# A change to a kernel

A Trainium2 kernel in raw Bass. Each change is traced through the code before it is run; then its result is given, and at the end why.

## The inputs

From the reference program:

~~~python
kernel_name = 'mk_xattn_ffn_d1_seqx_r4_f7578e'
_drawn_inputs = setup_inputs
def setup_inputs(seed: int=0):
    np.random.seed(seed)
    _w = jnp.asarray
    def _rec_inputs():
        import jax
        import jax.numpy as jnp
        _rk = jax.random.key(seed)
        x = 7.22e-05 + 1 * jax.random.normal(jax.random.fold_in(_rk, 1), (4, 512, 512), jnp.float32)
        _lenS = 512 - jax.random.randint(jax.random.fold_in(_rk, 7), (4,), 0, max(1, 512 // 4) + 1, jnp.int32)
        _lenS2 = 512 - jax.random.randint(jax.random.fold_in(_rk, 8), (4,), 0, max(1, 512 // 4) + 1, jnp.int32)
        _ctx_2048P = jax.random.normal(jax.random.fold_in(_rk, 11), (4, 16, 512), jnp.float32)
        _ctx_2048c = jax.random.dirichlet(jax.random.fold_in(_rk, 511), 0.3 * jnp.ones((16,), jnp.float32), (4, 512))
        _ctx_2048t = jnp.einsum('bsk,bkd->bsd', _ctx_2048c, _ctx_2048P)
        _ctx_2048t = _ctx_2048t * jax.lax.rsqrt(jnp.mean(jnp.square(_ctx_2048t)) + 1e-12) * 0.953939
        ctx_2048 = 4.13588e-05 + 0.999923 * (_ctx_2048t + 0.3 * jax.random.normal(jax.random.fold_in(_rk, 611), (4, 512, 512), jnp.float32))
        return (x, ctx_2048)
    x, ctx_2048 = _rec_inputs()
    def _L0_xattn_setup():
        import jax, jax.numpy as jnp
        import numpy as np
        N_HEAD = 8
        ALPHA = 5.0
        EPS = 1e-12
        def _l2norm(x, axis):
            n = jnp.sqrt(jnp.sum(x * x, axis=axis, keepdims=True))
            return x / jnp.maximum(n, EPS)
        key = jax.random.key(seed)
        kq, kk, kv = jax.random.split(key, 3)
        B, D, T = (4, 256, 512)
        q = jax.random.normal(kq, (B, D, T), dtype=jnp.float32)
        k = jax.random.normal(kk, (B, D, T), dtype=jnp.float32)
        v = jax.random.normal(kv, (B, D, T), dtype=jnp.float32)
        return {'q': q, 'k': k, 'v': v}
    _L0_xattn_all = _L0_xattn_setup()
    _L0_xattn_in = {k: v for k, v in _L0_xattn_all.items() if k in ()}
    del _L0_xattn_all
    def _L0_ffn_setup():
        import jax, jax.numpy as jnp
        import numpy as np
        B, T, D, E, H = (4, 512, 512, 4, 2048)
        TOPK = 2
        CAPACITY_FACTOR = 1
        key = jax.random.key(seed)
        k0, k1, k2, k3 = jax.random.split(key, 4)
        x = jax.random.normal(k0, (B, T, D), dtype=jnp.float32)
        Wg = jax.random.normal(k1, (D, E), dtype=jnp.float32) * 0.02
        bg = jnp.zeros((E,), dtype=jnp.float32)
        W1 = jax.random.normal(k2, (E, D, H), dtype=jnp.float32) * (1.0 / np.sqrt(D))
        W2 = jax.random.normal(k3, (E, H, D), dtype=jnp.float32) * (1.0 / np.sqrt(H))
        return {'x': x, 'Wg': Wg, 'bg': bg, 'W1': W1, 'W2': W2}
    _L0_ffn_all = _L0_ffn_setup()
    _L0_ffn_in = {k: v for k, v in _L0_ffn_all.items() if k in ('Wg', 'bg', 'W1', 'W2')}
    del _L0_ffn_all
    return {'x': x, 'ctx_2048': ctx_2048, 'L0_ffn_Wg': _L0_ffn_in['Wg'], 'L0_ffn_bg': _L0_ffn_in['bg'], 'L0_ffn_W1': _L0_ffn_in['W1'], 'L0_ffn_W2': _L0_ffn_in['W2']}
def setup_inputs(seed=0):
    import zlib
    import numpy as np
    out = dict(_drawn_inputs(seed))
    spreads = {'L0_ffn_bg': (0.0, 0.1)}
    factors = {}
    for name, (base, spread) in spreads.items():
        noise = np.random.default_rng([zlib.crc32(name.encode()), seed]).standard_normal(out[name].shape)
        drawn = base * np.exp(spread * noise) if base else spread * noise
        out[name] = jnp.asarray(drawn.astype(out[name].dtype))
    for name, factor in factors.items():
        out[name] = (out[name] * factor).astype(out[name].dtype)
    return out
~~~

## The kernel

This version passes the check below. Parts that the changes do not touch are left out, as marked.

~~~python
from contextlib import ExitStack
import concourse.bass as bass
from concourse import mybir
F32 = mybir.dt.float32
F32R = mybir.dt.float32r
BF16 = mybir.dt.bfloat16
U32 = mybir.dt.uint32
ALU = mybir.AluOpType
ACT = mybir.ActivationFunctionType
AX_X = mybir.AxisListType.X
P = 128
B, S, D = 4, 512, 512
# ... lines 13 to 17 left out
N_TOK = B * S
UNITS = N_TOK // P
TT = D // P
E, H = 4, 2048
CAP = N_TOK // E
ST = CAP // P
KD = D // P
# ... lines 25 to 27 left out
RAW_BUFS, SPLIT_BUFS = 2, 4
AHEAD = 2
# ... lines 30 to 34 left out
CW = CHUNK_M * P
HALF = KD * CW
KEY_LO, KEY_RANGE, WAYS, ROUNDS = -32.0, 64.0, 32, 6
# ... lines 38 to 40 left out
SIGNS = 2 * CAP
# ... lines 42 to 44 left out
EARLY = UNITS - 4
# ... lines 46 to 59 left out
def constants():
# ... lines 61 to 69 left out
    c[:, C_PICK:C_PICK + E] = p[:, None] == WAYS * np.arange(E)[None, :]
# ... lines 71 to 76 left out
    c[:, C_OWN:C_COUNT] = p[:, None] // WAYS == np.arange(E)[None, :]
# ... lines 78 to 82 left out
def xattn_moe_kernel(nc, x, ctx_in, Wg, bg, W1, W2, consts, out):
# ... lines 84 to 87 left out
    inv_dram = nc.dram_tensor("inv_dram", (2 * D,), F32, kind="Internal").ap()
    with ExitStack() as stack:
        def sem(name):
# ... lines 91 to 102 stand in the diff
        cmp_o = keep("cmp_o", [P, UNITS, E, E])
        rank = keep("rank", [P, UNITS, E])
        margin = keep("margin", [P, UNITS, E])
        p_exp = keep("p_exp", [P, UNITS, E])
        p_sel = keep("p_sel", [P, UNITS, E])
        key = keep("key", [P, UNITS, E])
# ... lines 109 to 116 stand in the diff
        count = keep("count", [P, 1])
        enough = keep("enough", [P, 1], BF16)
        junk = keep("junk", [P, N_TOK - SIGNS], BF16)
        junk_a = keep("junk_a", [P, SIGNS], BF16)
        excess = keep("excess", [P, 1])
        rest0 = keep("rest0", [P, 1])
# ... lines 123 to 134 left out
        count0 = keep("count0", [P, 1])
# ... lines 136 to 148 left out
        prob_all = keep("prob_all", [P, E, ST])
        credit = keep("credit", [P, 1])
# ... lines 151 to 156 stand in the diff
                return phase.enter_context(nc.sbuf_tensor(name, shape, dt))
            x_all = att("x_all", [P, UNITS, D])
            c_sb = [att(f"c_sb{n}", [P, D]) for n in range(2)]
            c_sq = att("c_sq", [P, D])
            x_norm = [att(f"x_norm{n}", [P, D]) for n in range(2)]
            x_sq = att("x_sq", [P, D])
            k_hi = [att(f"k_hi{n}", [P, D], F32R) for n in range(2)]
            k_lo = [att(f"k_lo{n}", [P, D], F32R) for n in range(2)]
            q_f = att("q_f", [P, D])
            q_hi = [att(f"q_hi{n}", [P, D], F32R) for n in range(2)]
            q_lo = [att(f"q_lo{n}", [P, D], F32R) for n in range(2)]
            v_t = [att(f"v_t{n}", [P, TT, 2, DH]) for n in range(2)]
            prob = [[att(f"prob{h}{n}", [P, D]) for n in range(TT)] for h in range(2)]
            o_sb = [att(f"o_sb{n}", [P, D]) for n in range(2)]
            p_sum = att("p_sum", [P, D])
            half_sum = [[att(f"half_sum{h}{n}", [P, D]) for n in range(2)] for h in range(2)]
            few = att("few", [P, 2 * FEW])
            few_sum = att("few_sum", [P, FEW])
            few_inv = att("few_inv", [P, FEW])
            p_inv = [att(f"p_inv{n}", [P, D]) for n in range(2)]
            o_norm = att("o_norm", [P, D])
            x2n = [att(f"x2n{n}", [P, D]) for n in range(2)]
            x2n_t = att("x2n_t", [P, KD, P])
            x2n_last = att("x2n_last", [P, KD, P])
            stats = att("stats", [P, 6])
            mv = [att(f"mv{n}", [P, 2]) for n in range(2)]
            var_e = [att(f"var_e{n}", [P, 1]) for n in range(2)]
            rstd = [att(f"rstd{n}", [P, 1]) for n in range(2)]
            pad = att("pad", [P, 1])
            pad2 = att("pad2", [P, 1])
            stats2 = att("stats2", [P, 6])
            mv2 = [att(f"mv2{n}", [P, 2]) for n in range(2)]
            var2_e = [att(f"var2_e{n}", [P, 1]) for n in range(2)]
            rstd2 = [att(f"rstd2{n}", [P, 1]) for n in range(2)]
            ss = att("ss", [P, 16])
            ss_max = att("ss_max", [P, 16])
# ... lines 193 to 198 stand in the diff
            xt_hi = ffn("xt_hi", [P, 2, KD, CAP], F32R)
            xt_lo = ffn("xt_lo", [P, 2, KD, CAP], F32R)
# ... lines 201 to 204 left out
            w_hi += [ffn(f"w_hi{n}", [P, 2 * HALF], F32R) for n in range(AHEAD, SPLIT_BUFS)]
            w_lo += [ffn(f"w_lo{n}", [P, 2 * HALF], F32R) for n in range(AHEAD, SPLIT_BUFS)]
        four = stack.enter_context(nc.psum_tensor("four", [P, 4, 512], F32))
        two = [stack.enter_context(nc.psum_tensor(f"two{n}", [P, 512], F32)) for n in range(2)]
        bank_t = stack.enter_context(nc.psum_tensor("bank_t", [P, 512], F32))
        bank_m = stack.enter_context(nc.psum_tensor("bank_m", [P, 512], F32))
        s_ps, o_ps = four, two
        four_flat = four[:, :, :].rearrange("p a t -> p (a t)")
# ... lines 213 to 242 left out
        q_split = sem("q_split")
# ... lines 244 to 246 left out
        exp_done = sem("exp_done")
# ... lines 248 to 254 left out
        few_out = sem("few_out")
        inv_in = sem("inv_in")
# ... lines 257 to 264 stand in the diff
        var2_done = sem("var2_done")
        rstd2_done = sem("rstd2_done")
# ... lines 267 to 270 left out
        logit_done = sem("logit_done")
        x2_stored = sem("x2_stored")
        x2n_stored = [sem(f"x2n_stored{n}") for n in range(2)]
        step = sem("step")
        e_neg = sem("e_neg")
        margin_done = sem("margin_done")
        key_set = sem("key_set")
        key_done = sem("key_done")
        key_t = sem("key_t")
        thr_done = sem("thr_done")
        signs_done = sem("signs_done")
        enough_done = sem("enough_done")
        n_ready = sem("n_ready")
        pick_done = sem("pick_done")
# ... lines 285 to 294 left out
        raw_in = [sem(f"raw_in{n}") for n in range(RAW_BUFS)]
# ... lines 296 to 309 left out
        def number(u):
            return 2 * u[0] + u[1]
        def after(u):
            return (u[0], 1) if u[1] == 0 else (u[0] + 1, 0)
        def before(u):
            return (u[0], 0) if u[1] == 1 else (u[0] - 1, 1)
# ... lines 316 to 338 left out
        def _(sp):
            def load_x(u):
                n = number(u)
                sp.dma_start(x_all[:, bass.ds(n, 1), :],
                             x_rows[bass.ds(n * P, P), :].rearrange("p (a d) -> p a d", a=1)
                             ).then_inc(x_in[u[1]], 16)
            def load_c(u):
                sp.dma_start(c_sb[u[1]][:, :], c_rows[bass.ds(number(u) * P, P), :]).then_inc(c_in[u[1]], 16)
            def load_chunk(e, c):
                n = c % RAW_BUFS
                up, down = raw_halves(n)
                sp.dma_start(up, W1[bass.ds(e, 1), :, c * CW:(c + 1) * CW]
                             .rearrange("a (k p) c -> p (a k) c", p=P)).then_inc(raw_in[n], 16)
                sp.dma_start(down, W2[bass.ds(e, 1), c * CW:(c + 1) * CW, :]
                             .rearrange("a (m p) d -> p (a m) d", p=P)).then_inc(raw_in[n], 16)
            load_x((0, 0))
            sp.dma_start(ident, consts[:, C_IDENT:C_IDENT + P]).then_inc(ident_in, 16)
            load_c((0, 0))
            load_x((0, 1))
            load_c((0, 1))
# ... lines 359 to 368 stand in the diff
                n = number(u)
                sp.wait_ge(x2n_done, n + 1)
                sp.dma_start(x2n_dram[bass.ds(n * P, P), :], x2n[u[1]][:, :]).then_inc(x2n_stored[u[1]], 16)
            def take_few(u):
                n = number(u)
                sp.wait_ge(sum_taken, n + 1)
                for h in range(2):
                    half = slice(h * P // 2, (h + 1) * P // 2)
                    for m in range(2):
                        row = QUAD * (2 * m + h)
                        sp.dma_start(few[half, m * FEW:(m + 1) * FEW], p_sum[row:row + 1, :]).then_inc(few_in, 16)
            def spread_inverse(u):
                n = number(u)
                sp.wait_ge(few_done, n + 1)
                sp.dma_start(inv_dram.rearrange("(p j) -> p j", j=FEW), few_inv[:, :]).then_inc(few_out, 16)
                sp.wait_ge(few_out, 16 * (n + 1))
                for h in range(2):
                    sp.dma_start(p_inv[u[1]][DH * h:DH * (h + 1), :],
                                 inv_dram[D * h:D * (h + 1)].rearrange("(a d) -> a d", a=1).broadcast_to([DH, D])
                                 ).then_inc(inv_in, 16)
            def load_next_x(u):
                sp.wait_ge(x_in[u[1]], 16 * u[0])
                load_x(u)
            def load_next_c(u):
                n = number(u)
                sp.wait_ge(k_split, n - 1)
                sp.wait_ge(v_ready, n - 1)
# ... lines 396 to 402 left out
            for c in range(RAW_BUFS):
                load_chunk(0, c)
            take_few((0, 0))
# ... lines 406 to 412 stand in the diff
                if c_next is not None:
                    load_next_c(c_next)
# ... lines 415 to 423 stand in the diff
                pass_unit((h - 2, 1), 3, (h + 1, 0), (h, 1))
# ... lines 425 to 438 stand in the diff
                    if last and k >= CHUNKS:
                        break
                    sp.wait_ge(wlo_done, e * CHUNKS + c + 1)
                    load_chunk(e if k < CHUNKS else e + 1, k % CHUNKS)
            run_experts(sp, expert)
            sp.wait_ge(x2_stored, 16 * UNITS)
            for n in range(2):
                sp.wait_ge(x2n_stored[n], 16 * UNITS // 2)
            sp.wait_ge(scattered, 16 * ST * E)
        @block.gpsimd
        def _(pool):
# ... lines 450 to 465 left out
            def key_remainders(u):
                n = number(u)
                pool.wait_ge(khi_done, n + 1)
# ... lines 469 to 484 stand in the diff
                inv_sqrt(rstd2[u[1]][:, :], var2_e[u[1]][:, :], 1).then_inc(rstd2_done, 1)
            nc.gpsimd.memset(x_got[:, :, :], 0.0).then_inc(got_clear, 1)
# ... lines 487 to 497 left out
            def first_low(c, q):
                pool.wait_ge(whi_done, c + 1)
                part = slice(q * HALF // 2, (q + 1) * HALF // 2)
                low_part = nc.gpsimd.tensor_tensor(w_lo[c][:, part], raw[c][:, part], w_hi[c][:, part].bitcast(F32),
# ... lines 502 to 504 left out
            def unit(u, behind, ahead):
                n = number(u)
                if ahead and behind:
                    pool.wait_ge(xn_done, n + 3 if ahead > 1 else UNITS)
                    key_remainders(after(u))
                if ahead:
                    if behind:
                        pool.wait_ge(exp_done, TT * n)
                    key_norms(after(u))
                if ahead > 1:
# ... lines 515 to 526 stand in the diff
            for q in range(2):
                first_low(0, q)
            pool.wait_ge(key_done, 2)
            first_low(0, 2)
            for q in range(3, 8):
                pool.wait_ge(thr_done, q - 1)
                first_low(q // 4, q % 4)
            pool.wait_ge(logit_done, UNITS)
            pool.wait_ge(x2_stored, 16 * UNITS)
# ... lines 536 to 538 left out
            def gather_x(e):
                pool.wait_ge(idx_done, e + 1)
                for t in range(ST):
                    nc.gpsimd.indirect_dma_start(
                        x_got[:, t, :], None, x2n_dram,
                        bass.IndirectOffsetOnAxis(idx_all[:, e, t:t + 1], 0),
                        bounds_check=N_TOK - 1, oob_is_err=False).then_inc(x_gathered[t], 16)
            gather_x(0)
            for e in range(E):
                if e > 0:
                    pool.wait_ge(scattered, 16 * ST * e)
                for t in range(ST):
                    nc.gpsimd.indirect_dma_start(
                        o_got[:, t, :], None, out_rows,
                        bass.IndirectOffsetOnAxis(idx_all[:, e, t:t + 1], 0),
# ... lines 554 to 563 left out
        def _(act):
# ... lines 565 to 576 left out
            def take_v(u, behind):
                n = number(u)
                if behind > 1:
                    act.wait_ge(pv_done, TT * (n - 1))
                nc.scalar.activation(v_t[u[1]][:, :, :, :],
                                     bank_t[:, :].rearrange("p (t h d) -> p t h d", t=TT, h=2),
                                     ACT.Copy).then_inc(v_taken, 1)
            def round_keys(u, reused):
                n = number(u)
                act.wait_ge(c_in[u[1]], 16 * (u[0] + 1))
                if reused:
                    act.wait_ge(scores_ready, TT * (n - 1))
                nc.scalar.activation(k_hi[u[1]][:, :], c_sb[u[1]][:, :], ACT.Copy).then_inc(khi_done, 1)
            def round_queries(u):
                act.wait_ge(q_done, number(u) + 1)
                nc.scalar.activation(q_hi[u[1]][:, :], q_f[:, :], ACT.Copy).then_inc(qhi_done, 1)
            def widen_queries(u):
                act.wait_ge(rq_done, number(u) + 1)
                act.wait_ge(rq_ready, number(u))
                nc.scalar.activation(wide_q[:, :, :, :], rnorm[u[1]][:, 1, :, :].unsqueeze(3)
                                     .broadcast_to([P, TT, 2, DH]), ACT.Copy).then_inc(wq_done, 1)
            def exponentials(u, t, reused):
                g = TT * number(u) + t
                act.wait_ge(scores_ready, g + 1)
                if reused:
                    act.wait_ge(pv_done, g - TT + 1)
# ... lines 603 to 607 left out
                last.then_inc(exp_done, 1)
            def take_o(u, reused):
                n = number(u)
                act.wait_ge(pv_done, TT * (n + 1))
                if reused:
                    act.wait_ge(on_done, n - 1)
                nc.scalar.activation(o_sb[u[1]][:, :], o_ps[0][:, :], ACT.Copy).then_inc(o_taken, 1)
            def take_sums(u, reused):
# ... lines 616 to 619 left out
                nc.scalar.activation(p_sum[:, :], o_ps[1][:, :], ACT.Copy).then_inc(sum_taken, 1)
            def take_x2t(u, bank=bank_t, rows=x2n_t):
                act.wait_ge(x2t_ready, number(u) + 1)
                nc.scalar.activation(rows[:, :, :], bank[:, :].rearrange("p (k t) -> p k t", k=KD),
                                     ACT.Copy).then_inc(x2t_taken, 1)
            def split_hi(e, c):
                act.wait_ge(raw_in[c % RAW_BUFS], 32 * ((CHUNKS // RAW_BUFS) * e + c // RAW_BUFS + 1))
                nc.scalar.activation(w_hi[c % SPLIT_BUFS][:, :], raw[c % RAW_BUFS][:, :], ACT.Copy
                                     ).then_inc(whi_done, 1)
# ... lines 629 to 638 left out
            def unit(u, behind, ahead):
                if behind:
                    take_sums(before(u), behind > 1)
                if ahead:
                    square_keys(after(u), behind + 1)
                    take_v(after(u), behind + 1)
                if ahead:
                    round_queries(after(u))
                exponentials(u, 2, behind > 0)
                exponentials(u, 3, behind > 0)
                if ahead > 1:
                    square_queries(after(after(u)), True)
                if behind > 2:
                    take_x2t(before(before(before(u))))
                if ahead:
                    act.wait_ge(rk_done, number(u) + 2)
                    exponentials(after(u), 0, True)
                    exponentials(after(u), 1, True)
# ... lines 657 to 682 stand in the diff
                count_signs(r)
            for t in range(ST):
                act.wait_ge(xt_ready, t + 1)
                nc.scalar.activation(xt_hi[:, 0, :, t * P:(t + 1) * P],
                                     (bank_t, bank_m, *two)[t][:, :].rearrange("p (k t) -> p k t", k=KD),
                                     ACT.Copy).then_inc(xthi_done, 1)
            def expert(e, last):
                for m in range(MT):
# ... lines 691 to 694 left out
                    if m % CHUNK_M == 0:
                        c = m // CHUNK_M + AHEAD
                        if c < CHUNKS:
                            split_hi(e, c)
                        elif not last:
                            split_hi(e + 1, c - CHUNKS)
            run_experts(act, expert)
        @block.vector
        def _(dve):
# ... lines 704 to 708 left out
            def gather_statistics(u):
# ... lines 710 to 714 left out
                nc.vector.tensor_scalar(var_e[u[1]][:, :], mv[u[1]][:, 1:2], LN_EPS, None, ALU.add).then_inc(var_done, 1)
            def normalize(u):
                n = number(u)
                dve.wait_ge(rstd_done, n + 1)
                nc.vector.tensor_scalar(x_norm[u[1]][:, :], x_all[:, bass.ds(n, 1), :].rearrange("p a d -> p (a d)"),
                                        mv[u[1]][:, 0:1], rstd[u[1]][:, 0:1], ALU.subtract, ALU.mult).then_inc(xn_done, 1)
            def sum_query_squares(u):
                n = number(u)
                dve.wait_ge(xsq_done, n + 1)
                nc.vector.tensor_reduce(ss[:, 8:16], x_sq[:, :].rearrange("p (g d) -> p g d", d=DH), AX_X,
                                        ALU.add).then_inc(ssq_done, 1)
# ... lines 726 to 728 left out
            def sum_key_squares(u):
                n = number(u)
                dve.wait_ge(csq_done, n + 1)
                nc.vector.tensor_reduce(ss[:, 0:8], c_sq[:, :].rearrange("p (g d) -> p g d", d=DH), AX_X,
                                        ALU.add).then_inc(ssk_done, 1)
# ... lines 734 to 736 left out
            def take_logits(u, bank=bank_t):
                n = number(u)
                dve.wait_ge(logit_ready, n + 1)
                nc.vector.tensor_tensor(logits[:, bass.ds(n, 1), :].rearrange("p a e -> p (a e)"),
                                        bank[:, 0:E], bgb[:, :], ALU.add).then_inc(logit_done, 1)
            def queries(u):
                n = number(u)
                dve.wait_ge(rq_ready, n + 1)
                nc.vector.scalar_tensor_tensor(q_f[:, :], x_norm[u[1]][:, :], ALPHA, bank_m[:, :], ALU.mult, ALU.mult
                                               ).then_inc(q_done, 1)
            def query_remainders(u):
# ... lines 748 to 750 left out
                nc.vector.tensor_tensor(q_lo[u[1]][:, :], q_f[:, :], q_hi[u[1]][:, :].bitcast(F32), ALU.subtract
                                        ).then_inc(q_split, 1)
            def widen_queries(u):
                dve.wait_ge(rq_done, number(u) + 1)
                nc.vector.tensor_copy(wide_q[:, :, :, :], rnorm[u[1]][:, 1, :, :].unsqueeze(3)
                                      .broadcast_to([P, TT, 2, DH])).then_inc(wq_done, 1)
            def invert_few(u):
                n = number(u)
                dve.wait_ge(few_in, 64 * (n + 1))
                nc.vector.tensor_tensor(few_sum[:, :], few[:, 0:FEW], few[:, FEW:2 * FEW], ALU.add
                                        ).then_inc(few_added, 1)
                dve.wait_ge(few_added, n + 1)
# ... lines 763 to 769 stand in the diff
                if reused:
                    dve.wait_ge(sums_ready, number(u))
                nc.vector.tensor_tensor(half_sum[h][n][:, :], prob[h][2 * n][:, :], prob[h][2 * n + 1][:, :],
                                        ALU.add).then_inc(halves_done[h], 1)
            def residual(u, late=0):
                n = number(u)
# ... lines 776 to 796 stand in the diff
                nc.vector.memset(pad2[:, :], 0.0)
                nc.vector.bn_aggr(mv2[u[1]][:, :], stats2[:, :]).then_inc(mv2_done, 1)
                dve.wait_ge(mv2_done, n + 1)
                nc.vector.tensor_scalar(var2_e[u[1]][:, :], mv2[u[1]][:, 1:2], LN_EPS, None, ALU.add).then_inc(var2_done, 1)
            def normalize_x2(u, reused):
                n = number(u)
                xu = x_all[:, bass.ds(n, 1), :].rearrange("p a d -> p (a d)")
# ... lines 804 to 806 left out
                nc.vector.tensor_scalar(x2n[u[1]][:, :], xu, mv2[u[1]][:, 0:1], rstd2[u[1]][:, 0:1], ALU.subtract, ALU.mult
# ... lines 808 to 826 left out
            for n in range(2):
                nc.vector.tensor_copy(parts[:, :, :, n], cst[:, C_TOK + n * UNITS:C_TOK + (n + 1) * UNITS]
                                      .unsqueeze(1).broadcast_to([P, E, UNITS])).then_inc(bf_done, 1)
            statistics((1, 0))
            gather_statistics((1, 0))
            done = [0]
            def put(ins):
                done[0] += 1
                ins.then_inc(step, 1)
            def link(ins):
                put(ins)
                dve.wait_ge(step, done[0])
            def keys_of(a, b):
                four_d = [P, b - a, E, E]
                l_j = logits[:, a:b, :].unsqueeze(2).broadcast_to(four_d)
                l_i = logits[:, a:b, :].unsqueeze(3).broadcast_to(four_d)
                tie = cst[:, C_TIE:C_TIE + E * E].rearrange("p (i j) -> p i j", i=E).unsqueeze(1).broadcast_to(four_d)
                me = cst[:, C_SELF:C_SELF + E * E].rearrange("p (i j) -> p i j", i=E).unsqueeze(1).broadcast_to(four_d)
                put(nc.vector.tensor_tensor(cmp_o[:, a:b, :, :], l_j, me, ALU.add))
                others = done[0]
                put(nc.vector.tensor_tensor(cmp_b[:, a:b, :, :], l_j, l_i, ALU.is_equal))
                equal = done[0]
                put(nc.vector.tensor_tensor(cmp_a[:, a:b, :, :], l_j, l_i, ALU.is_gt))
                dve.wait_ge(step, others)
                put(nc.vector.tensor_reduce(other[:, a:b, :], cmp_o[:, a:b, :, :], AX_X, ALU.max))
                others = done[0]
                dve.wait_ge(step, equal)
                put(nc.vector.tensor_tensor(cmp_b[:, a:b, :, :], cmp_b[:, a:b, :, :], tie, ALU.mult))
                equal = done[0]
                dve.wait_ge(step, others)
                put(nc.vector.tensor_tensor(margin[:, a:b, :], logits[:, a:b, :], other[:, a:b, :], ALU.subtract))
                others = done[0]
                dve.wait_ge(step, equal)
                put(nc.vector.tensor_tensor(cmp_a[:, a:b, :, :], cmp_a[:, a:b, :, :], cmp_b[:, a:b, :, :], ALU.add))
                equal = done[0]
                dve.wait_ge(step, others)
                nc.vector.tensor_scalar(clamped[:, a:b, :], margin[:, a:b, :], KEY_MAX, KEY_MIN,
                                        ALU.min, ALU.max).then_inc(margin_done, 1)
                dve.wait_ge(step, equal)
                put(nc.vector.tensor_reduce(rank[:, a:b, :], cmp_a[:, a:b, :, :], AX_X, ALU.add))
                equal = done[0]
                dve.wait_ge(margin_done, 1 if a == 0 else 2)
                put(nc.vector.tensor_scalar(squeezed[:, a:b, :], clamped[:, a:b, :], 1.0 / KEY_SQUEEZE,
                                            KEY_BEND / KEY_SQUEEZE - KEY_BEND, ALU.mult, ALU.add))
                others = done[0]
                dve.wait_ge(step, equal)
                put(nc.vector.tensor_scalar(key_b[:, a:b, :], rank[:, a:b, :], 1.5, KEY_OUT, ALU.is_ge, ALU.mult))
                dve.wait_ge(step, others)
                link(nc.vector.tensor_tensor(bent[:, a:b, :], clamped[:, a:b, :], squeezed[:, a:b, :], ALU.max))
                nc.vector.tensor_tensor(key[:, a:b, :], bent[:, a:b, :], key_b[:, a:b, :], ALU.add
                                        ).then_inc(key_set, 1)
            def unit(u, behind, ahead):
                if ahead:
                    queries(after(u))
                if ahead > 1:
                    normalize(after(after(u)))
                if ahead > 2:
                    statistics(after(after(after(u))))
                if ahead:
                    query_remainders(after(u))
                if behind > 2 and ahead:
                    normalize_x2(before(before(before(u))), behind > 4)
                if ahead:
                    sum_key_squares(after(u))
                if ahead > 2:
                    gather_statistics(after(after(after(u))))
                for h in range(2):
# ... lines 894 to 913 stand in the diff
            width = KEY_RANGE / WAYS
            put(nc.vector.memset(low[:, :], KEY_LO))
# ... lines 916 to 943 stand in the diff
                final = r == ROUNDS - 1
                if r == 0:
                    dve.wait_ge(key_t, 2)
                    link(nc.vector.tensor_scalar(junk[:, early - SIGNS:], four_flat[:, early:], thr[:, 0:1], None,
                                                 ALU.is_ge, ALU.add, accum_out=count[:, :]))
                else:
                    dve.wait_ge(thr_done, r + 1)
                    link(nc.vector.tensor_scalar(junk[:, :], four_flat[:, SIGNS:], thr[:, 0:1], None,
                                                 ALU.is_ge, ALU.add, accum_out=count[:, :]))
                dve.wait_ge(signs_done, r + 1)
                if final:
                    link(nc.vector.scalar_tensor_tensor(enough_f[:, :], count[:, :], 2.0, excess[:, :],
                                                        ALU.mult, ALU.is_ge))
                    nc.vector.tensor_scalar(enough_e[:, :], cst[:, C_OWN:C_OWN + E], enough_f[:, 0:1], None, ALU.mult
                                            ).then_inc(enough_done, 1)
                    dve.wait_ge(t_ready, 1)
                    put(nc.vector.tensor_copy(low_e[:, :], bank_t[:, 0:E]))
                    put(nc.vector.tensor_scalar(next_e[:, :], bank_t[:, 0:E], width, None, ALU.add))
                else:
                    nc.vector.scalar_tensor_tensor(enough[:, :], count[:, :], 2.0, (excess if r else rest0)[:, :],
                                                   ALU.mult, ALU.is_ge).then_inc(enough_done, 1)
# ... lines 965 to 979 left out
                dve.wait_ge(step, done[0])
# ... lines 981 to 987 left out
                elif r < ROUNDS - 2:
                    nc.vector.scalar_tensor_tensor(thr[:, :], n_enough, width, thr_base[:, :],
                                                   ALU.mult, ALU.add).then_inc(thr_done, 1)
# ... lines 991 to 993 left out
                else:
# ... lines 995 to 997 left out
                    nc.vector.tensor_scalar(thr[:, :], cst[:, C_KVEC:C_KVEC + 1], width, low[:, 0:1],
                                            ALU.mult, ALU.add).then_inc(thr_done, 1)
# ... lines 1000 to 1028 left out
            def one_hot(e, a, b):
                shape = [P, b - a, P]
                nc.vector.tensor_tensor(onehot[:, a:b, :],
                                        cst[:, C_COUNT:C_COUNT + P].unsqueeze(1).broadcast_to(shape),
                                        s_lo[:, bass.ds(e, 1), a:b].rearrange("p a t -> p (a t)").unsqueeze(2)
                                        .broadcast_to(shape), ALU.is_equal).then_inc(oh_done, 1)
# ... lines 1035 to 1042 left out
            def slots_of(e, bank):
# ... lines 1044 to 1046 left out
                nc.vector.tensor_scalar(idx_all[:, e, :], row[:, 0, :], NO_TOKEN, None, ALU.add).then_inc(idx_done, 1)
                nc.vector.tensor_reduce(prob_all[:, e, :], got[:, :, 2:PAY], AX_X, ALU.add).then_inc(prob_done, 1)
            def next_slots(e, bank):
                got = bank[:, 0:ST * PAY].rearrange("p (s c) -> p s c", c=PAY)
                dve.wait_ge(found_ready, e + 1)
                nc.vector.tensor_reduce(prob_all[:, bass.ds(e, 1), :].rearrange("p a s -> p (a s)"), got[:, :, 2:PAY],
                                        AX_X, ALU.add).then_inc(prob_done, 1)
                nc.vector.tensor_reduce(row[:, 1, :], got[:, :, 0:2], AX_X, ALU.add).then_inc(row_done, 1)
                dve.wait_ge(row_done, e)
                nc.vector.tensor_scalar(idx_all[:, bass.ds(e, 1), :].rearrange("p a s -> p (a s)"), row[:, 1, :],
                                        NO_TOKEN, None, ALU.add).then_inc(idx_done, 1)
# ... lines 1058 to 1085 left out
            dve.wait_ge(wlo_done, AHEAD)
            nc.vector.memset(credit[:, :], 0.0).then_inc(y_done, ST)
            def expert(e, last):
# ... lines 1089 to 1108 left out
                for t in range(ST):
                    dve.wait_ge(acc_ready, ST * e + t + 1)
                    nc.vector.scalar_tensor_tensor(o_got[:, t, :], acc_ps[:, t, :], prob_all[:, bass.ds(e, 1), t],
                                                   o_got[:, t, :], ALU.mult, ALU.add).then_inc(y_done, 1)
            run_experts(dve, expert)
        @block.tensor
        def _(pe):
# ... lines 1116 to 1132 left out
            def scores(u, t, reused):
                if reused:
                    pe.wait_ge(exp_done, TT * number(u) + t - 1)
# ... lines 1136 to 1143 left out
            def weighted_values(u, t, reused=False):
                pe.wait_ge(exp_done, TT * number(u) + t + 1)
                if reused:
                    pe.wait_ge(o_taken, number(u))
# ... lines 1148 to 1178 left out
            def router_logits(u, bank=bank_t, rows=x2n_t):
                pe.wait_ge(x2t_taken, number(u) + 1)
                for k in range(KD):
                    last = nc.tensor.matmul(bank[:, 0:E], rows[:, k, :], wg[:, k, :],
                                            start=(k == 0), stop=(k == KD - 1))
                last.then_inc(logit_ready, 1)
            def idle_products(n):
                for _ in range(n):
                    nc.tensor.matmul(four[:, 3, :], idle_in[:, 0:P], idle_in[:, :], start=True, stop=True)
# ... lines 1188 to 1197 left out
            pe.wait_ge(q_split, 1)
# ... lines 1199 to 1202 left out
            def unit(u, behind, ahead):
# ... lines 1204 to 1207 left out
                if ahead:
                    if behind > 3:
                        pe.wait_ge(logit_done, n - 3)
# ... lines 1211 to 1217 left out
                weighted_values(u, 0, behind > 0)
                weighted_values(u, 1)
                if ahead > 1:
                    pe.wait_ge(q_done, n + 2)
                    transpose_queries(after(after(u)))
                if behind > 2:
                    if ahead:
                        pe.wait_ge(v_taken, n + 2)
                    else:
                        pe.wait_ge(logit_done, n - 3)
                    transpose_x2(before(before(before(u))))
                if ahead:
                    pe.wait_ge(q_split, n + 2)
# ... lines 1231 to 1233 left out
                    if behind > 2:
                        router_logits(before(before(before(u))))
                    weighted_values(u, 2)
                    weighted_values(u, 3)
# ... lines 1238 to 1247 stand in the diff
                pe.wait_ge(key_done, part)
                for t in range(a, b):
# ... lines 1250 to 1268 stand in the diff
                if r == ROUNDS - 1:
                    pe.wait_ge(pick_done, 1)
                    nc.tensor.matmul(bank_t[:, 0:E], cst[:, C_ONES:C_ONES + P], lowpick[:, :], start=True, stop=True
                                     ).then_inc(t_ready, 1)
                    pe.wait_ge(enough_done, r + 1)
                    nc.tensor.matmul(bank_m[:, 0:E], ones_b[:, :], enough_e[:, :], start=True, stop=True
                                     ).then_inc(n_ready, 1)
                else:
                    pe.wait_ge(enough_done, r + 1)
                    nc.tensor.matmul(bank_m[:, 0:1], block_b[:, :], enough[:, :], start=True, stop=True
# ... lines 1279 to 1285 left out
            idle_products(9)
# ... lines 1287 to 1377 left out
~~~

## The check

Each version is built for the chip and then run in the instruction-level simulator with its race detector on. The run must end, and the outputs must be finite and agree with the reference within bounds. A version can fail by a data race, a semaphore race, a deadlock, NaN or inf, wrong values, a read of memory that it has not written, or a refusal by the build. The simulator fills memory that was never written with NaN and refuses most reads of bytes that still belong to an earlier tile.

## Change 1, to the kernel above

~~~diff
--- before.py
+++ after.py
@@ -91,12 +91,12 @@
             return stack.enter_context(nc.semaphore(name))
         def keep(name, shape, dt=F32):
             return stack.enter_context(nc.sbuf_tensor(name, shape, dt))
+        raw = [keep(f"raw{n}", [P, 2 * HALF]) for n in range(RAW_BUFS)]
+        w_hi = [keep(f"w_hi{n}", [P, 2 * HALF], F32R) for n in range(AHEAD)]
+        w_lo = [keep(f"w_lo{n}", [P, 2 * HALF], F32R) for n in range(AHEAD)]
         cst = keep("cst", [P, C_ALL])
         wg = keep("wg", [P, KD, E])
         bgb = keep("bgb", [P, E])
-        raw = [keep(f"raw{n}", [P, 2 * HALF]) for n in range(RAW_BUFS)]
-        w_hi = [keep(f"w_hi{n}", [P, 2 * HALF], F32R) for n in range(AHEAD)]
-        w_lo = [keep(f"w_lo{n}", [P, 2 * HALF], F32R) for n in range(AHEAD)]
         logits = keep("logits", [P, UNITS, E])
         cmp_a = keep("cmp_a", [P, UNITS, E, E])
         cmp_b = keep("cmp_b", [P, UNITS, E, E])
@@ -109,8 +109,6 @@
         key_b = keep("key_b", [P, UNITS, E])
         other = keep("other", [P, UNITS, E])
         clamped = keep("clamped", [P, UNITS, E])
-        squeezed = keep("squeezed", [P, UNITS, E])
-        bent = keep("bent", [P, UNITS, E])
         key_w = keep("key_w", [P, UNITS, E, WAYS])
         thr = keep("thr", [P, 1])
         low = keep("low", [P, 1])
@@ -151,6 +149,7 @@
         x_got = keep("x_got", [P, ST, D])
         o_got = keep("o_got", [P, ST, D])
         idle_in = keep("idle_in", [P, D], BF16)
+        keep("same_row", [P, 8])
         ident = cst[:, C_IDENT:C_IDENT + P]
         with ExitStack() as phase:
             def att(name, shape, dt=F32):
@@ -193,6 +192,8 @@
             rnorm = [att(f"rnorm{n}", [P, 2, TT, 2]) for n in range(2)]
             wide_q = att("wide_q", [P, TT, 2, DH])
             power = att("power", [P, 16])
+            squeezed = att("squeezed", [P, UNITS, E])
+            bent = att("bent", [P, UNITS, E])
         with ExitStack() as phase:
             def ffn(name, shape, dt=F32):
                 return phase.enter_context(nc.sbuf_tensor(name, shape, dt))
@@ -257,8 +258,6 @@
         o_taken = sem("o_taken")
         inv_done = sem("inv_done")
         on_done = sem("on_done")
-        late_norm = sem("late_norm")
-        late_done = sem("late_done")
         x2_done = sem("x2_done")
         bn2_done = sem("bn2_done")
         mv2_done = sem("mv2_done")
@@ -359,10 +358,9 @@
             sp.dma_start(cst[:, C_BEFORE:], consts[:, C_BEFORE:]).then_inc(cst_in, 16)
             sp.dma_start(wg[:, :, :], Wg.rearrange("(k p) e -> p k e", p=P)).then_inc(wg_in, 16)
             sp.dma_start(bgb[:, :], bg.rearrange("(a e) -> a e", a=1).broadcast_to([P, E])).then_inc(bg_in, 16)
-            def store_x2(u, done=False):
-                n = number(u)
-                if not done:
-                    sp.wait_ge(x2_done, n + 1)
+            def store_x2(u):
+                n = number(u)
+                sp.wait_ge(x2_done, n + 1)
                 sp.dma_start(out_rows[bass.ds(n * P, P), :].rearrange("p (a d) -> p a d", a=1),
                              x_all[:, bass.ds(n, 1), :]).then_inc(x2_stored, 16)
             def store_x2n(u):
@@ -406,7 +404,7 @@
             load_next_c((2, 0))
             spread_inverse((0, 0))
             end = UNITS // 2 - 1
-            def pass_unit(u, behind, x_next, c_next, late=False):
+            def pass_unit(u, behind, x_next, c_next):
                 take_few(u)
                 if x_next is not None:
                     load_next_x(x_next)
@@ -415,9 +413,7 @@
                 if behind > 1:
                     store_x2n(before(before(u)))
                 spread_inverse(u)
-                if late:
-                    sp.wait_ge(late_done, 1)
-                store_x2(before(u), late)
+                store_x2(before(u))
             pass_unit((0, 1), 1, (3, 0), (2, 1))
             pass_unit((1, 0), 2, (3, 1), (3, 0))
             with sp.Fori(3, end) as h:
@@ -425,14 +421,11 @@
                 pass_unit((h - 1, 0), 3, (h + 1, 1), (h + 1, 0))
             pass_unit((end - 2, 1), 3, None, (end, 1))
             for u in ((end - 1, 0), (end - 1, 1), (end, 0)):
-                pass_unit(u, 3, None, None, u == (end, 0))
+                pass_unit(u, 3, None, None)
             store_x2n((end - 1, 1))
-            sp.wait_ge(late_done, 2)
-            store_x2((end, 0), True)
-            store_x2n((end, 0))
-            sp.wait_ge(x2_done, UNITS - 2)
-            store_x2((end, 1), True)
-            store_x2n((end, 1))
+            for u in ((end, 0), (end, 1)):
+                store_x2(u)
+                store_x2n(u)
             def expert(e, last):
                 for c in range(CHUNKS):
                     k = c + RAW_BUFS
@@ -469,16 +462,6 @@
                 nc.gpsimd.tensor_tensor(k_lo[u[1]][:, :], c_sb[u[1]][:, :], k_hi[u[1]][:, :].bitcast(F32),
                                         ALU.subtract).then_inc(k_split, 1)
                 pool.wait_ge(k_split, n + 1)
-            def residual(u, turn):
-                n = number(u)
-                xu = x_all[:, bass.ds(n, 1), :].rearrange("p a d -> p (a d)")
-                pool.wait_ge(o_taken, n + 1)
-                pool.wait_ge(inv_in, 32 * (n + 1))
-                pool.wait_ge(q_split, UNITS)
-                nc.gpsimd.tensor_tensor(q_f[:, :], o_sb[u[1]][:, :], p_inv[u[1]][:, :], ALU.mult
-                                        ).then_inc(late_norm, 1)
-                pool.wait_ge(late_norm, turn)
-                nc.gpsimd.tensor_tensor(xu, xu, q_f[:, :], ALU.add).then_inc(late_done, 1)
             def finish(u):
                 n = number(u)
                 pool.wait_ge(var2_done, n + 1)
@@ -515,12 +498,9 @@
                     query_norms(after(after(u)))
                 if ahead > 2:
                     prepare(after(after(after(u))))
-                if not ahead:
-                    residual(before(before(u)), 1)
                 if behind > 1:
                     finish(before(before(u)))
             run_units(pool, unit)
-            residual((UNITS // 2 - 1, 0), 2)
             finish((UNITS // 2 - 1, 0))
             finish((UNITS // 2 - 1, 1))
             pool.wait_ge(x2n_done, UNITS)
@@ -657,26 +637,23 @@
                 if ahead > 1:
                     widen_queries(after(after(u)))
                     round_keys(after(after(u)), True)
-                if ahead:
-                    take_o(u, behind > 1)
-                else:
-                    act.wait_ge(key_set, 1)
-                    nc.scalar.activation(key_w[:, 0:EARLY, :, :], key[:, 0:EARLY, :].unsqueeze(3)
-                                         .broadcast_to([P, EARLY, E, WAYS]), ACT.Copy).then_inc(key_done, 1)
-                    split_hi(0, 0)
-                    act.wait_ge(late_norm, 1)
-                    take_o(u, False)
-                    split_hi(0, 1)
+                if not ahead:
+                    for c in range(AHEAD):
+                        split_hi(0, c)
+                take_o(u, behind > 1)
             run_units(act, unit)
+            take_x2t((UNITS // 2 - 2, 1))
+            take_x2t((UNITS // 2 - 1, 0), bank_m)
+            take_x2t((UNITS // 2 - 1, 1), rows=x2n_last)
+            act.wait_ge(key_set, 1)
+            nc.scalar.activation(key_w[:, 0:EARLY, :, :], key[:, 0:EARLY, :].unsqueeze(3)
+                                 .broadcast_to([P, EARLY, E, WAYS]), ACT.Copy).then_inc(key_done, 1)
             def count_signs(r):
                 act.wait_ge(thr_done, r + 1)
                 nc.scalar.activation(junk_a[:, :], four_flat[:, 0:SIGNS], ACT.Sign, scale=-1.0, bias=thr[:, 0:1],
                                      accum_out=excess[:, :]).then_inc(signs_done, 1)
             act.wait_ge(key_t, 1)
             count_signs(0)
-            take_x2t((UNITS // 2 - 2, 1))
-            take_x2t((UNITS // 2 - 1, 0), bank_m)
-            take_x2t((UNITS // 2 - 1, 1), rows=x2n_last)
             act.wait_ge(margin_done, 2)
             nc.scalar.activation(p_exp[:, :, :], clamped[:, :, :], ACT.Exp, scale=-1.0).then_inc(e_neg, 1)
             for r in range(1, ROUNDS):
@@ -763,7 +740,6 @@
                 nc.vector.reciprocal(few_inv[:, :], few_sum[:, :]).then_inc(few_done, 1)
             def invert_sums(u):
                 dve.wait_ge(sums_ready, number(u) + 1)
-                dve.wait_ge(late_norm, 1)
                 nc.vector.reciprocal(p_inv[u[1]][:, :], o_ps[1][:, :]).then_inc(inv_done, 1)
             def half_sums(u, n, h, reused):
                 dve.wait_ge(exp_done, TT * number(u) + 2 * n + 2)
@@ -776,21 +752,17 @@
                 xu = x_all[:, bass.ds(n, 1), :].rearrange("p a d -> p (a d)")
                 dve.wait_ge(o_taken, n + 1)
                 if late:
+                    dve.wait_ge(x2_done, n)
                     dve.wait_ge(inv_done, late)
                 else:
                     dve.wait_ge(inv_in, 32 * (n + 1))
                 nc.vector.tensor_tensor(o_norm[:, :], o_sb[u[1]][:, :], p_inv[u[1]][:, :], ALU.mult).then_inc(on_done, 1)
-                dve.wait_ge(on_done, UNITS - 2 if late else n + 1)
+                dve.wait_ge(on_done, n + 1)
                 nc.vector.tensor_tensor(xu, xu, o_norm[:, :], ALU.add).then_inc(x2_done, 1)
-            def statistics_x2(u, late=0):
+            def statistics_x2(u):
                 n = number(u)
                 xu = x_all[:, bass.ds(n, 1), :].rearrange("p a d -> p (a d)")
-                if late < 3 and late > 0:
-                    dve.wait_ge(late_done, late)
-                elif late:
-                    dve.wait_ge(x2_done, UNITS - 2)
-                else:
-                    dve.wait_ge(x2_done, n + 1)
+                dve.wait_ge(x2_done, n + 1)
                 nc.vector.memset(pad[:, :], 0.0)
                 nc.vector.bn_stats(stats2[:, :], xu).then_inc(bn2_done, 1)
                 dve.wait_ge(bn2_done, n + 1)
@@ -894,20 +866,18 @@
                     half_sums(u, 0, h, behind > 0)
                 if not ahead:
                     normalize_x2(before(before(before(u))), True)
-                    dve.wait_ge(logit_done, EARLY)
-                    keys_of(0, EARLY)
+                    residual(before(before(u)))
                 if behind:
                     invert_few(before(u))
                 if ahead > 1:
                     sum_query_squares(after(after(u)))
                 for h in range(2):
                     half_sums(u, 1, h, behind > 0)
-                if not ahead:
-                    statistics_x2(before(before(u)), 1)
                 if behind > 2 and ahead:
                     take_logits(before(before(before(u))))
-                if behind > 1 and ahead:
-                    residual(before(before(u)))
+                if behind > 1:
+                    if ahead:
+                        residual(before(before(u)))
                     statistics_x2(before(before(u)))
             run_units(dve, unit)
             end = (UNITS // 2 - 1, 1)
@@ -916,28 +886,31 @@
             nc.vector.tensor_scalar(thr[:, :], cst[:, C_KVEC:C_KVEC + 1], width, KEY_LO, ALU.mult, ALU.add
                                     ).then_inc(thr_done, 1)
             invert_sums(end)
+            residual(before(end))
             residual(end, 1)
             normalize_x2(before(before(end)), True)
             take_logits(before(before(before(end))))
-            statistics_x2(before(end), 2)
-            statistics_x2(end, 3)
+            statistics_x2(before(end))
+            statistics_x2(end)
             normalize_x2(before(end), True)
             take_logits(before(before(end)))
             normalize_x2(end, True)
+            dve.wait_ge(logit_done, EARLY)
+            keys_of(0, EARLY)
+            take_logits(before(end), bank_m)
+            take_logits(end)
             early = EARLY * P
-            dve.wait_ge(key_t, 1)
-            dve.wait_ge(thr_done, 1)
-            link(nc.vector.tensor_scalar(junk[:, 0:early - SIGNS], four_flat[:, SIGNS:early], thr[:, 0:1], None,
-                                         ALU.is_ge, ALU.add, accum_out=count0[:, :]))
-            take_logits(before(end), bank_m)
-            dve.wait_ge(signs_done, 1)
-            put(nc.vector.scalar_tensor_tensor(rest0[:, :], count0[:, :], -2.0, excess[:, :], ALU.mult, ALU.add))
-            take_logits(end)
             dve.wait_ge(logit_done, UNITS)
             keys_of(EARLY, UNITS)
             dve.wait_ge(key_set, 2)
             nc.vector.tensor_copy(key_w[:, EARLY:, :, :], key[:, EARLY:, :].unsqueeze(3)
                                   .broadcast_to([P, UNITS - EARLY, E, WAYS])).then_inc(key_done, 1)
+            dve.wait_ge(key_t, 1)
+            dve.wait_ge(thr_done, 1)
+            link(nc.vector.tensor_scalar(junk[:, 0:early - SIGNS], four_flat[:, SIGNS:early], thr[:, 0:1], None,
+                                         ALU.is_ge, ALU.add, accum_out=count0[:, :]))
+            dve.wait_ge(signs_done, 1)
+            put(nc.vector.scalar_tensor_tensor(rest0[:, :], count0[:, :], -2.0, excess[:, :], ALU.mult, ALU.add))
             def part(n):
                 return parts[:, :, :, n].rearrange("p e t -> p t e")
             for r in range(ROUNDS):
@@ -1238,10 +1211,10 @@
                     sums(u, behind)
                 else:
                     last_sums(u, 0)
-                    router_logits(before(before(before(u))))
                     last_sums(u, 1)
                     weighted_values(u, 2)
                     weighted_values(u, 3)
+                    router_logits(before(before(before(u))))
             run_units(pe, unit)
             end = (UNITS // 2 - 1, 1)
             def transpose_keys(a, b, part):
@@ -1250,19 +1223,20 @@
                     last = nc.tensor.transpose(four[:, t // 4, (t % 4) * P:(t % 4 + 1) * P],
                                                key_w[:, t, :, :].rearrange("p e w -> p (e w)"), ident)
                 last.then_inc(key_t, 1)
-            pe.wait_ge(exp_done, TT * UNITS)
-            transpose_keys(0, EARLY, 1)
             idle_products(12)
             pe.wait_ge(logit_done, UNITS - 3)
             transpose_x2(before(before(end)))
-            idle_products(2)
+            idle_products(3)
             router_logits(before(before(end)))
             transpose_x2(before(end), bank_m)
             pe.wait_ge(logit_done, UNITS - 2)
             transpose_x2(end)
             router_logits(before(end), bank_m)
             router_logits(end, rows=x2n_last)
-            idle_products(10)
+            idle_products(2)
+            pe.wait_ge(exp_done, TT * UNITS)
+            transpose_keys(0, EARLY, 1)
+            idle_products(2)
             transpose_keys(EARLY, UNITS, 2)
             pe.wait_ge(logit_done, UNITS)
             for r in range(ROUNDS):
~~~

### Trace

1. Diff walk, in order.
 - `raw`, `w_hi`, `w_lo` are allocated before `cst`, an address shift only. `squeezed` and `bent` move from `keep` to `att`. `same_row` [P, 8] is new and unused.
 - Semaphores `late_norm` and `late_done` go.
 - SP: `store_x2` always waits `x2_done`, and the tail stores units 14 and 15 in a loop.
 - Pool: `residual` is removed, along with its waits on `o_taken`, `inv_in`, `q_split` and `late_norm`.
 - ACT: the early `key_w` copy leaves the last unit and follows three `take_x2t`. `split_hi(0, 0)` and `(0, 1)` precede `take_o`. `count_signs(0)` follows the copy.
 - DVE: residuals 13 and 14 return. `keys_of(0, EARLY)` moves to the tail. The waits on `key_t` 1 and `signs_done` 1 move behind the late `key_w` copy.
 - PE: `router_logits` of unit 12 moves behind `weighted_values(u, 3)`. `transpose_keys(0, EARLY, 1)` moves behind all router logits. The idle counts change.

2. Space. `same_row` adds 32 bytes per partition. `squeezed` and `bent` are 16*4*4 = 256 bytes each, so `keep` shrinks by 480 net while the attention phase ends 32 bytes higher. Growth is small and the total cannot be formed.

3. Do `squeezed` and `bent` now alias live data? Their bytes may be shared with `ffn` tensors. Both are used only in `keys_of`, and the second call ends before `key_set` 2. `xt_hi` is written after `xt_ready`, which needs gathered rows and hence the thresholds. `w_hi[2]` is written in the expert loop, behind that. The other `ffn` tensors are in left-out lines; no printed line conflicts.

4. Residual chain, u = 15 (`ahead` = 0). DVE runs `residual` of 13: `inv_in` 448 comes from SP's `spread_inverse` of 13, which needs `few_done` 14, given in DVE's unit 14. Then `invert_few(14)` gives `few_done` 15, for which SP waits before `store_x2` of 13. No cycle. `take_o(15)` waits `on_done` 14, which residual 13 gives, so `o_sb[1]` has been read before it is rewritten.

5. `o_norm` reuse. Residual 14 follows `statistics_x2` of 13, which waits `x2_done` 14. Residual 15 waits `x2_done` n = 15, so the add of unit 14 has read `o_norm`. `p_inv[1]`, written by `invert_sums(15)`, was last read by residual 13, whose multiply was covered by the wait `on_done` 14. These reuses hold.

6. With Pool's residual gone, `x2_done` totals 16, and `store_x2` and `statistics_x2` wait n + 1 = 15 and 16. All increments are DVE's, each waited for before the next. `q_f` has no late writer any more.

7. PE: `idle_products(12)` writes `four` bank 3 ahead of the explicit `exp_done` wait. Does ACT still read scores there? `weighted_values(u, 3)` of unit 15 waits `exp_done` 4*15+3+1 = 64 and precedes it on PE, so every exponential is finished. The later `idle_products(2)` hits bank 3 while ACT reads columns 0:1024 (banks 0, 1) and DVE 1024:1536 (bank 2). The banks are disjoint, and keys 12 to 15 overwrite bank 3 afterwards.

8. Tail progress, looking for a cycle. PE waits `logit_done` 13, given by DVE `take_logits` of 12, whose product was issued in unit 15. PE transposes 13, ACT `take_x2t(13)`, router 13; DVE takes 13, giving `logit_done` 14; PE transposes 15; ACT takes 14 and 15; routers 14 and 15 follow. DVE needs nothing from ACT's key copy up to `take_logits(end)`. ACT's `key_set` 1 comes from DVE's `keys_of(0, 12)`. `count_signs(0)` needs `key_t` 1 from PE, which needs `key_done` 1. No cycle appears.

9. `split_hi(0, 0)` and `(0, 1)` before `take_o(15)` need `raw_in` 32 each. SP issues those loads before its first `take_few`, so ACT is not held for ever.

10. `key_done` has two producers. ACT: `nc.scalar.activation(key_w[:, 0:EARLY, ...` then `.then_inc(key_done, 1)`. DVE: `nc.vector.tensor_copy(key_w[:, EARLY:, ...` then `.then_inc(key_done, 1)`. PE runs `pe.wait_ge(key_done, part)` with part 1 for tokens 0 to 11 and part 2 for 12 to 15. Value 1 is meant to be ACT's. What makes ACT's increment come first?
 In the code before, DVE ran `dve.wait_ge(key_t, 1)` ahead of its copy. `key_t` 1 came from PE's early transposes, themselves behind `key_done` 1, so ACT's increment preceded DVE's.

11. After the change DVE runs `keys_of(0, EARLY)` (`key_set` 1), `take_logits` of 14 and 15, `dve.wait_ge(logit_done, UNITS)`, `keys_of(EARLY, UNITS)`, `dve.wait_ge(key_set, 2)`, the copy, and only then `dve.wait_ge(key_t, 1)`. Can one of the earlier waits carry ACT's copy?
 - `logit_ready` 16 comes from PE `router_logits(end, rows=x2n_last)`, which waits `x2t_taken` 16. That is ACT's `take_x2t` of 15, placed in front of ACT's key copy.
 - `step`, `margin_done` and `key_set` are incremented by DVE alone in `keys_of`.
 - `thr_done` 1 is DVE's own.
 None reaches past ACT's copy. Both copies follow from `key_set` 1, which does not order one after the other.

12. Concrete schedule. `key_set` = 1, and ACT starts its copy of 12*4*32 = 1536 elements per partition. By the Trainium skill's ScalarE page an ACTIVATE with immediate operands takes about 186 ns + 0.833 ns per element, about 1.5 us here. DVE runs about a dozen small dependent operations and a 512-element copy meanwhile, a comparable time. Nothing forbids DVE's increment landing first. `key_done` = 1 then releases `transpose_keys(0, EARLY, 1)`, and PE reads `key_w[:, 0:12]` with ACT's write unfinished. Even where ACT wins, the wait for 1 can be met by either increment. Separate engines synchronise only through semaphores, as the architecture page states.

13. Remaining waits. Pool's `key_done` 2 and PE's part 2 need both increments, so they are safe. `signs_done` 1 on DVE has ACT as sole producer. `count0` is written with `link` and read after it.

14. Weighing. Buffers, banks and progress hold where printed. The fault is the wait `key_done` >= 1: two unordered increments from ACT and DVE can meet it, since the `key_t` 1 wait that ordered them now stands after DVE's copy. This ambiguity exists on every schedule; the data race on `key_w` is its consequence on some. The forecast is a semaphore race.

Verdict before the run: it fails with a semaphore race (chance of passing: 7 in 100).

### Result

The version failed with a semaphore race.

~~~text
SemaphoreRace: DVE (I-2605) increments semaphore 166:key_done from 1 to 2 and is not ordered after PE (I-4131)'s wait for it >= 1, which can be met by Activation (I-1544) (incremented it to 1) and also by this update: on hardware the wait may pass after either.
~~~

## Trying a fix

Steps 10 to 12 found this: I-1544 is ACT's `key_w` copy, I-2605 DVE's, and I-4131 PE's wait on semaphore 166, `key_done` >= 1. DVE's increment must follow that wait; restoring `dve.wait_ge(key_t, 1)` ahead of its copy supplies the order.

~~~diff
--- before.py
+++ after.py
@@ -904,7 +904,7 @@
             keys_of(EARLY, UNITS)
             dve.wait_ge(key_set, 2)
+            dve.wait_ge(key_t, 1)
             nc.vector.tensor_copy(key_w[:, EARLY:, :, :], key[:, EARLY:, :].unsqueeze(3)
                                   .broadcast_to([P, UNITS - EARLY, E, WAYS])).then_inc(key_done, 1)
-            dve.wait_ge(key_t, 1)
             dve.wait_ge(thr_done, 1)
             link(nc.vector.tensor_scalar(junk[:, 0:early - SIGNS], four_flat[:, SIGNS:early], thr[:, 0:1], None,
~~~

PE raises `key_t` to 1 only after its wait for `key_done` >= 1, so DVE's increment now follows that wait, and only ACT's can meet it. No cycle arises: PE's early transposes need ACT's copy, which needs `key_set` 1, and all logits are taken before. Counts and space are unchanged. What remains is a fault hidden behind this message, perhaps in left-out lines that share bytes with `squeezed` and `bent`. Chance of passing: 88 in 100.

The patched version passed the check.

The run confirms the cause: the message is gone and no second fault followed, though the patched version was not run on a chip. The patch cures the fault itself, since DVE's increment can no longer meet the wait meant for ACT's. It gives up the overlap of DVE's copy with ACT's copy and PE's early transposes. `dve.wait_ge(key_done, 1)` at the same place would order DVE's increment after ACT's without waiting for the transposes. That order is enough, so "must follow that wait", said before the run, is stricter than the rule.

## Why change 1 failed

A count names no producer. Where a wait means one engine's increment, another engine's equal increment of that semaphore which the wait does not count must be ordered after the wait or after the increments that the wait counts; the message applies this rule. Before the change DVE's wait on PE's early transposes gave that order, and the change set that wait behind the copy.

On a chip the hole is real: engines synchronise only through semaphores, per the Trainium skill's architecture page. Had DVE finished first, PE would transpose `key_w` rows still being written. In the reported run ACT came first, and DVE has some fifteen small operations before its copy, so harm depends on timing (not run).

The trace in hindsight. The forecast was right, and by the true cause. Steps 10 and 11 decided it. The message confirms the either-increment reading of step 12. Its 1536 elements and about 1.5 us recount correctly, as do `inv_in` 448, `exp_done` 64 and the 480 net bytes. Step 10 misnames the ranges: `t` counts units of 128 tokens, so part 1 covers units 0 to 11 and part 2 units 12 to 15, not single tokens. Step 3 rested partly on left-out lines about `ffn` tensors, and it wrongly places all the others there: `xt_lo` and the further `w_lo` are declared in printed lines, though their writes are left out. The patched version keeps that layout, so the simulator accepts it. The same run supports steps 8 and 9 on progress. "A comparable time" in step 12 is an estimate that no run measured.

To carry over. When a wait is moved past an instruction that increments a semaphore shared by two or more engines, check whether that wait was what ordered this increment after a wait for the lower value, or after the increments which that lower wait counts.
